# Graph-network layer: edge messages, destination sums, node update and row normalisation

A Trainium2 kernel in raw Bass, and a series of changes to it. Each change is traced through the code, then its result is given.

The kernel runs one graph-network layer over 6,250 nodes of 128 channels. A prologue multiplies `x` into a node table in DRAM and turns the source and destination ids into the per-partition layouts `src_e` and `dst_e`. The main loop takes the edges in pairs of 512-edge groups, four pairs to a body: the sync queue loads `ea` and `ew`, TensorE carries the attributes through `psT`, `psH` and `psE`, ScalarE makes the sigmoid weights `tw`, GpSimd gathers source rows, and VectorE adds messages to those rows and adds windowed sums into `acc`. Blocks of 512 nodes whose sums are complete get a second product and a row normalisation, and a closing branch handles what is left. Each engine runs its own instruction stream, buffers alternate by step, and named semaphores with explicit waits order every hand-over.

## The inputs

The reference program's inputs, by name, type and shape:

~~~text
x: float32 [6250, 128]
src: int32 [106250]
dst: int32 [106250]
edge_attr_64: float32 [106250, 64]
edge_weight: float32 [106250]
L0_gnn_We1: float32 [64, 128]
L0_gnn_be1: float32 [128]
L0_gnn_We2: float32 [128, 128]
L0_gnn_be2: float32 [128]
L0_gnn_Wt: float32 [1, 128]
L0_gnn_bt: float32 [128]
L0_gnn_Wn1: float32 [256, 128]
L0_gnn_bn1: float32 [128]
L0_gnn_Wn2: float32 [128, 128]
L0_gnn_bn2: float32 [128]
~~~

## The kernel

This version passes the check below. Parts that the changes do not touch are left out, as marked.

~~~python
from contextlib import ExitStack
import concourse.bass as bass
from concourse import mybir
ALU = mybir.AluOpType
ACT = mybir.ActivationFunctionType
AX_X = mybir.AxisListType.X
F32 = mybir.dt.float32
BF16 = mybir.dt.bfloat16
I32 = mybir.dt.int32
DVE_ENGINE = mybir.EngineType.DVE
PE_ENGINE = mybir.EngineType.PE
ACT_ENGINE = mybir.EngineType.Activation
SP_ENGINE = mybir.EngineType.SP
P = 128
TILES = 4
GE = TILES * P
SG = 4
SE = SG * GE
W = 64
EPS = 1e-5
NEWTON = 3
NEWTON_START = 0x5f375a86
RSTD_STEPS = 3 + 3 * NEWTON
BT = 4
XCH = 2
RING = 4
PAIR = 2
PE2 = PAIR * GE
EF_LAG, MSG_LAG, H_LAG, SUM_LAG, ADD_LAG, SUPER_LAG = 1, 2, 3, 3, 4, 6
RAW, RAW_BEFORE = 8, 4
ORDER = [0, 2, 1, 3]
SRC_AT = 7
W1, IDS = W + 1, 13
PART = (6, PAIR * TILES - 6)
CLOSE_FROM = 20
FETCH_ROWS, FETCH_STEPS = 13, 10
FETCHED = list(range(17, 98, FETCH_STEPS))
ACT_ROWS, ACT_STEPS, ACT_FROM = 6, 22, 10
ACT_FETCHED = list(range(ACT_FROM + ACT_STEPS, 100, ACT_STEPS))
def gnn_kernel(nc, x, src, dst, edge_attr, edge_weight, We1, be1, We2, be2, Wt, bt, Wn1, bn1, Wn2, bn2, out):
    N, C = x.shape
    E, F = edge_attr.shape
    SUPERS = 1 + E // SE
    G = SUPERS * SG
    SHARED = SUPERS * SE - E
    PAIRS = G // PAIR
    BODY = 4
    SLOTS = PAIR * BODY
    TURNS = SUPERS // 2
    SPAN_TABLES = 4
    SUFFIX_STEPS = next(n for n in range(16) if 1 << n >= SUPERS)
    STEPS = PAIRS + SUPER_LAG - 1
    ROWS = [P, G - P]
    BN = BT * P
    FULL = N // BN
    LAST = N - FULL * BN
    BLOCKS = [(P, BT)] * FULL + [(LAST, 1)]
    CHUNKS = FULL // XCH
    JOBS = BLOCKS + [(P, BT)] * RAW_BEFORE
    ZERO = -(-(N + W) // len(BLOCKS))
# ... lines 61 to 63 left out
    table = nc.dram_tensor("node_table", (N, C), F32).ap()
    spans_dram = nc.dram_tensor("spans_dram", (G, 2), I32).ap()
    with ExitStack() as ctx:
        def sb(name, shape, dt=F32):
            return ctx.enter_context(nc.sbuf_tensor(name, shape, dt))
        def psum(name, shape):
            return ctx.enter_context(nc.psum_tensor(name, shape, F32))
        def sem(name):
            return ctx.enter_context(nc.semaphore(name))
# ... lines 73 to 82 left out
        x_sb = sb("x_sb", [P, len(BLOCKS), BT * C])
        staged_own = sb("staged_own", [P, 3, BT * C])
        raw_own = sb("raw_own", [P, RAW - RAW_BEFORE, GE])
        acc = sb("acc", [P, 2, N + W])
        sums, counts = acc[:, 0, :], acc[:, 1, :]
        zero_c = sb("zero_c", [P, 1])
        src_rows = sb("src_rows", [P, 2, GE], I32)
        dst_rows = sb("dst_rows", [P, 2, GE], I32)
        span_f = sb("span_f", [P, 2, 2])
        span_i = sb("span_i", [P, 2, 2], I32)
        src_e = sb("src_e", [P, G, TILES], I32)
        raw_e = sb("raw_e", [P, RAW, TILES], I32)
        dst_e = sb("dst_e", [P, G, TILES])
# ... lines 96 to 173 left out
        last_pre, last_h = sem("last_pre"), sem("last_h")
        more_first, more_onehot, more_moved, more_hits, more_counted, more_sum, more_added = (
            sem(n) for n in ("more_first", "more_onehot", "more_moved", "more_hits", "more_counted", "more_sum",
                             "more_added"))
        staged, lowest_step, mean_var_ready = sem("staged"), sem("lowest_step"), sem("mean_var_ready")
        end_ps, end_y = sem("end_ps"), sem("end_y")
        mean_var = sb("mean_var", [P, BT + 1, 2])
        var, half, rstd, shift = (sb(n, [P, BT + 1]) for n in ("var", "half", "rstd", "shift"))
        bits = sb("bits", [P, BT + 1], I32)
        class Room:
            def __init__(self, name, rows, n, at, free, bank, sums, counts, y, x_at):
                self.rows, self.bank, self.sums, self.counts, self.y, self.x_at = rows, bank, sums, counts, y, x_at
                self.at = at
# ... lines 187 to 192 left out
        def tiled(a):
            return a.rearrange("p (t c) -> p t c", c=C)
# ... lines 195 to 200 left out
        def by_block(a):
            return a[0:FULL * BN].rearrange("(b p t) c -> p b (t c)", p=P, t=BT), a[FULL * BN:N]
# ... lines 203 to 205 left out
        def wait(eng, semaphore, value):
            if not (isinstance(value, int) and value <= 0):
                eng.wait_ge(semaphore, value)
        def wait_table(eng):
            for r, n in enumerate((RING, RING, len(BLOCKS) - 2 * RING)):
                eng.wait_ge(table_out[r], 16 * n)
        def live(i, k, lag):
            return not isinstance(i, int) or 0 <= i * BODY + k - lag < PAIRS
        def upto(n):
            return min(n, PAIRS) if isinstance(n, int) else n
        def super_at(i, k):
            return i * 2 + (k - SUPER_LAG) // 2
        def super_live(i, k):
            return k % 2 == 0 and (not isinstance(i, int) or 0 <= super_at(i, k) < SUPERS)
        def super_place(k):
            return (k - SUPER_LAG) * PAIR % SLOTS
# ... lines 222 to 261 left out
        STAGE, TILE, Y, SCALE, ROWS_AT = 0, 1, 3, 0, 1
        def count_blocks(eng, name):
            blocks = eng.alloc_register(name)
            eng.reg_mov(blocks, 0)
            return blocks
        def lowest_of(engine, i):
            return nc.values_load(lowest[0:1, bass.ds(i * 2 - 2, 1)], engines=(engine,), min_val=0, max_val=N - 1)
# ... lines 269 to 274 left out
        def widest_of(engine, m):
            return nc.values_load(widest[0:1, bass.ds(m, 1)], engines=(engine,), min_val=0, max_val=N - 1)
        def span_of(engine, g):
            return (nc.values_load(spans[0:1, bass.ds(g, 1), 0], engines=(engine,), min_val=0, max_val=N - 1),
                    nc.values_load(spans[0:1, bass.ds(g, 1), 1], engines=(engine,), min_val=0, max_val=N - 1))
        def least_of(engine, g):
            return nc.values_load_multi_w_load_instructions(
                spans[0:1, bass.ds(g, PAIR), 0], engines=(engine,), min_val=0, max_val=N - 1,
                skip_runtime_bounds_check_because="the least of the group's nodes, which the inputs bound")[1]
        def numbers_of(engine, p, parts):
            g = p * PAIR + PAIR - 1
            return nc.values_load_multi_w_load_instructions(
                src_rows[g % P:g % P + 1, g // P, :].rearrange("a (p j) -> a j p", j=TILES)
                [:, ORDER[TILES - 1], parts.start:parts.stop], engines=(engine,), min_val=0, max_val=N - 1,
                skip_runtime_bounds_check_because="the edge's source node, which the inputs bound")[1]
        def by_group(a):
            return [a[E - SE:E].rearrange("(g e) -> g e", e=GE),
                    a[0:(P - SG) * GE].rearrange("(g e) -> g e", e=GE),
                    a[(P - SG) * GE:(G - SG) * GE].rearrange("(g e) -> g e", e=GE)]
# ... lines 294 to 301 left out
        N_WEIGHTS = len(loads_act) + len(loads_sp)
        @block.sync
        def _(sp):
            def load_x(c):
                sp.dma_start(x_sb[:, c * XCH:(c + 1) * XCH, :],
                             x_blocks[:, c * XCH:(c + 1) * XCH, :]).then_inc(x_in[c], 16)
            def load_rows(tile, a, landed):
                last, first, second = by_group(a)
                for to, of in ((tile[0:SG, 0, :], last), (tile[SG:P, 0, :], first), (tile[0:ROWS[1], 1, :], second)):
                    sp.dma_start(to, of).then_inc(landed, 16)
            def edges_of(n):
                return (E - SE if n < 2 else (n // 2 - 1) * SE) + n % 2 * PE2
            def load_edges(n):
                sp.dma_start(ea[n // 2 % 2][:, n % 2 * PAIR:(n % 2 + 1) * PAIR, :],
                             edge_attr[bass.ds(edges_of(n), PE2), :].rearrange("(g p j) f -> p g (j f)", p=P, j=TILES))\
                    .then_inc(ea_in[n % BODY], 16)
            def load_weights_of(n):
                sp.dma_start(ew[n // 2 % 2][:, n % 2 * PAIR:(n % 2 + 1) * PAIR, :].rearrange("p g e -> p (g e)"),
                             edge_weight[bass.ds(edges_of(n), PE2)].rearrange("(a e) -> a e", a=1).to_broadcast([P, PE2]))\
                    .then_inc(ew_in[n % BODY], 16)
            def load_raw_e(n, a, b):
                part = src[E - SE:E] if a < SG else src[0:SE]
                sp.dma_start(raw_e[:, a:b, :], part.rearrange("(g p j) -> p g j", p=P, j=TILES)
                             [:, a % SG:(b - 1) % SG + 1, :]).then_inc(raw_e_in[n], 16)
            load_raw_e(0, 0, 2)
            for c in range(CHUNKS):
# ... lines 328 to 330 left out
                if c == 3:
                    load_raw_e(2, 4, 8)
                    load_rows(src_rows, src, src_in)
            sp.dma_start(x_sb[0:LAST, FULL, 0:C], x_last).then_inc(x_in[CHUNKS], 16)
            load_rows(dst_rows, dst, dst_in)
            for to, of in loads_sp:
                sp.dma_start(to, of).then_inc(weights_in, 16)
            for b, (rows, n) in enumerate(BLOCKS):
                sp.wait_ge(table_ready, b + 1)
                sp.dma_start(table_blocks[:, b, :] if b < FULL else table_last,
                             table_sb[b][0:rows, 0:n * C]).then_inc(table_out[min(b // RING, 2)], 16)
# ... lines 342 to 345 left out
            load_weights_of(1)
            sp.wait_ge(span_ready, 2)
            for r in range(2):
                sp.dma_start(spans_dram[r * P:r * P + ROWS[r], :], span_i[0:ROWS[r], r, :]).then_inc(span_out, 16)
            load_edges(2)
            load_edges(3)
            sp.wait_ge(span_out, 32)
            sp.dma_start(spans[:, :, :], spans_dram.rearrange("(a g) k -> a g k", a=1)).then_inc(spans_in, 16)
            for to, of in loads_late:
                sp.dma_start(to, of).then_inc(late_in, 16)
            load_weights_of(2)
            load_weights_of(3)
            def fetch_rows(n):
# ... lines 359 to 361 left out
                if f == 0 and at == 0:
                    wait_table(sp)
                if at == 0 and f > 1:
                    sp.wait_ge(placed, f - 1)
                parts = range(at * FETCH_ROWS, min((at + 1) * FETCH_ROWS, P))
                rows = numbers_of(SP_ENGINE, FETCHED[f], parts)
# ... lines 368 to 370 left out
            for n in range(BODY, PAIRS):
                sp.wait_ge(eaT_ps, n - BODY + 1)
                load_edges(n)
                if n == BODY:
                    sp.wait_ge(src_in, 48)
                fetch_rows(n)
                sp.wait_ge(tw_ready, n - BODY + 1)
                load_weights_of(n)
            sp.wait_ge(last.y_done, 1)
            sp.dma_start(out_last, x_sb[0:LAST, FULL, 0:C]).then_inc(y_out, 16)
        @block.gpsimd
        def _(pool):
            pool.memset(ident[:, :], 0.0).then_inc(ident_ready, 1)
            pool.wait_ge(ident_ready, 1)
            pool.affine_select(out=ident[:, :], in_=ident[:, :], compare_op=ALU.not_equal, fill=1.0,
                               base=0, pattern=[[-1, P]], channel_multiplier=1).then_inc(ident_ready, 1)
            pool.iota(window_ids[:, :], pattern=[[1, W]], base=0, channel_multiplier=0,
                      allow_small_or_imprecise_dtypes=True).then_inc(window_ids_ready, 1)
            pool.iota(split_ids[:, :, :], pattern=[[IDS, W1 // IDS], [1, IDS + 1]], base=0, channel_multiplier=0,
                      allow_small_or_imprecise_dtypes=True).then_inc(window_ids_ready, 1)
            pool.memset(zero_c[:, :], 0.0).then_inc(zero_ready, 1)
            def gather_rows(to, rows, index, landed, by=16):
                pool.indirect_dma_start(to, None, rows, bass.IndirectOffsetOnAxis(index, 0)).then_inc(landed, by)
            for g in range(RAW):
                if g % 2 == 0 and g <= SG:
                    pool.wait_ge(raw_e_in[g // 2], 16)
                for t in range(TILES):
                    gather_rows(raw_rows[g][:, t * C:(t + 1) * C], x, raw_e[:, g, ORDER[t]:ORDER[t] + 1], raw_in[g])
            pool.wait_ge(src_e_ready, 2)
            wait_table(pool)
            for p in range(RAW // PAIR, PAIRS):
                if p >= CLOSE_FROM:
                    pool.wait_ge(pre_ready, p - 1)
                    pool.nop(nofuse=True)
                elif p >= RAW // PAIR + BODY:
                    pool.wait_ge(pre_ready, p - (BODY - 1))
                    pool.nop(nofuse=True)
                for q in range(PAIR):
                    for t in range(TILES):
                        if p in FETCHED + ACT_FETCHED and q * TILES + t == PAIR * TILES - 1:
                            continue
                        if p < PAIRS - 1:
                            landed = gather_in[p % BODY][0 if q * TILES + t < PART[0] else 1]
                        else:
                            landed = last_gather_in[0 if q == 0 else 1 + t]
                        gather_rows(gathered[:, p % BODY * PAIR + q, t * C:(t + 1) * C], table,
                                    src_e[:, p * PAIR + q, t:t + 1], landed,
                                    32 if p in FETCHED + ACT_FETCHED and q * TILES + t == PAIR * TILES - 2 else 16)
        @block.scalar
        def _(act):
            for to, of in loads_first:
                act.dma_start(to, of).then_inc(wn1_in, 16)
            for to, of in loads_act:
                act.dma_start(to, of).then_inc(weights_in, 16)
            act.wait_ge(zero_ready, 1)
            nc.scalar.activation(shift[:, 0:1], zero_c[:, :], ACT.Sigmoid).then_inc(full.y_done, 1)
            def zero_counts(b):
                at = slice(b * ZERO, min(N + W, (b + 1) * ZERO))
                nc.scalar.activation(counts[:, at], zero_c[:, :].to_broadcast([P, at.stop - at.start]), ACT.Copy)\
                    .then_inc(tables_zero, 1)
            for b, (rows, n) in enumerate(JOBS):
                act.wait_ge(xT_ps, b + 1)
                wait(act, table_ps, b - (RING - 1))
                nc.scalar.activation(xT[:, b % RING, 0:n, 0:rows],
                                     xT_banks[b % 2].rearrange("p (t n) -> p t n", t=BT)[:, 0:n, 0:rows],
                                     ACT.Copy).then_inc(xT_ready, 1)
                if b < len(BLOCKS):
                    zero_counts(b)
# ... lines 439 to 441 left out
            def copy_sums(g, k):
                act.wait_ge(sum_ps, g + 1)
                nc.scalar.activation(found[:, k % BODY, :, 0, :], pair_sums, ACT.Copy).then_inc(sums_ready, 1)
            def place_rows(p):
                act.wait_ge(pre_ready, p - (BODY - 1))
                to = gathered[:, p % BODY * PAIR + PAIR - 1, (TILES - 1) * C:TILES * C]
                if p in FETCHED:
                    f = FETCHED.index(p)
                    act.wait_ge(rows_in[f % 2], (f // 2 + 1) * (16 * P))
                    nc.scalar.activation(to, fetched[:, f % 2, :], ACT.Copy).then_inc(placed, 1)
                else:
                    f = ACT_FETCHED.index(p)
                    act.wait_ge(act_rows_in[f % 2], (f // 2 + 1) * (16 * P))
                    nc.scalar.activation(to, act_fetched[:, f % 2, :], ACT.Copy).then_inc(act_placed, 1)
            def fetch_rows(s):
                f, at = divmod(s - ACT_FROM, ACT_STEPS)
# ... lines 458 to 469 left out
            def relu(at):
                return nc.scalar.activation(at, at, ACT.Relu)
# ... lines 472 to 478 left out
            def copy_raw(n):
                act.wait_ge(raw_xT_ps, n + 1)
                nc.scalar.activation(raw_xT, raw_bank, ACT.Copy).then_inc(raw_xT_ready, 1)
            def step(i, k):
# ... lines 483 to 498 left out
                if live(i, k, 0):
                    act.wait_ge(eaT_ps, s + 1)
                    nc.scalar.activation(eaT[:, k % 2, :], psT[:, :], ACT.Copy).then_inc(eaT_ready, 1)
                if s < RAW - RAW_BEFORE - 1:
                    copy_raw(s)
# ... lines 504 to 516 left out
                        relu_h1(s)
                if s == RAW - RAW_BEFORE - 2:
                    copy_raw(s + 1)
            def weigh(s):
                act.wait_ge(ew_in[s % BODY], s // BODY * 16 + 16)
                wait(act, efw_ready, s - 1)
                nc.scalar.activation(
                    tw[:, s % 2, :].rearrange("c (o i m) -> c o i m", o=2, i=2),
                    ew[s // 2 % 2][:, s % 2 * PAIR:(s % 2 + 1) * PAIR, :]
                    .rearrange("c q (p i o) -> c o i (q p)", i=2, o=2),
                    ACT.Sigmoid, bias=bt_c[:, :], scale=wt_c[:, :]).then_inc(tw_ready, 1)
            def relu_h1(s):
                act.wait_ge(h1_ps, s + 1)
                nc.scalar.activation(h1[:, s % 2, :], psH[:, :, :].rearrange("p r e -> p (r e)"), ACT.Relu,
                                     bias=be1_c[:, :]).then_inc(h1_ready, 1)
            def copy_tiles(t):
                nc.scalar.activation(y_rows[:, t:t + 2, :].rearrange("p t c -> p (t c)"), y_ps, ACT.Copy)\
                    .then_inc(y_copied, 1)
            def make_rows(room, b, tiles):
                act.wait_ge(room.shift_ready, b + 1)
                act.nop(nofuse=True)
                for t in tiles:
                    nc.scalar.activation(room.x_at(b, t, 1).rearrange("p a c -> p (a c)"), room.y[:, t, :],
                                         ACT.Identity, bias=shift[:, t:t + 1], scale=rstd[:, t:t + 1])\
                        .then_inc(room.y_done, 1)
            def make_block(b):
                make_rows(full, b, range(BT))
                store_block(b)
            def store_block(b):
                act.wait_ge(full.y_done, b * BT + (BT + full.free))
                act.dma_start(out_blocks[:, bass.ds(b, 1), :], x_sb[:, bass.ds(b, 1), :]).then_inc(y_out, 16)
            def stage(b):
                for to, of in ((staged_counts, counts), (staged_sums, sums)):
                    nc.scalar.activation(to.rearrange("c (t p) -> c t p", t=BT),
                                         of[:, bass.ds(b * BN, BN)].rearrange("c (p t) -> c t p", t=BT), ACT.Copy)\
                        .then_inc(staged, 1)
            def finish(i, k):
                if k == STAGE and 1 <= i <= TURNS:
                    low["before"] = low.get("now")
                if k == STAGE and 1 <= i < TURNS:
                    act.wait_ge(acc_added, (i * BODY - ADD_LAG + 1) * PAIR)
                    low["now"] = lowest_of(ACT_ENGINE, i)
                    finish_one(act, act_staged, low["now"], stage, True)
                if k == ROWS_AT and 2 <= i <= TURNS:
                    finish_one(act, blocks, low["before"], make_block, True)
            low = {}
            straight_line(act, step, finish)
            b = act.snap(blocks, min_val=0, max_val=FULL)
            with act.If(b < FULL):
                b = act.snap(blocks, min_val=0, max_val=FULL - 1)
                make_rows(full, b, range(BT // 2))
                store_block(b)
                with act.If(b < FULL - 1):
                    with act.Fori(b + 1, FULL) as b:
                        make_block(b)
            act.wait_ge(y_out, 16 * (FULL + 1))
        @block.tensor
        def _(pe):
            def transpose_ids(a, b):
                rows = ids_f[0:ROWS[b], a, b, :].rearrange("g (p j) -> g j p", j=TILES)
                for q, j in enumerate(ORDER):
                    mm = nc.tensor.transpose(ids_banks[a][b][:, q * P:q * P + ROWS[b]], rows[:, j, :],
                                             ident[0:ROWS[b], 0:ROWS[b]])
                mm.then_inc((src_ps, dst_ps)[a], 1)
            def transpose_x(b):
                rows, n = JOBS[b]
                if b >= len(BLOCKS):
                    pe.wait_ge(raw_in[b - len(BLOCKS)], 16 * TILES)
                elif b % XCH == 0:
                    pe.wait_ge(x_in[b // XCH], 16)
                wait(pe, xT_ready, b - 1)
                of = x_sb[0:rows, b, :] if b < len(BLOCKS) else raw_rows[b - len(BLOCKS)]
                for q in range(n):
                    mm = nc.tensor.transpose(xT_banks[b % 2][:, q * P:q * P + rows],
                                             of[:, q * C:(q + 1) * C], ident[0:rows, 0:rows])
                mm.then_inc(xT_ps, 1)
            def multiply_x(b):
                rows, n = JOBS[b]
                pe.wait_ge(xT_ready, b + 1)
                wait(pe, table_ready, b - 3)
                for q in range(n):
                    mm = nc.tensor.matmul(table_banks[b % 4][0:rows, q * P:(q + 1) * P], xT[:, b % RING, q, 0:rows],
                                          wn1[:, 0, :], start=True, stop=True)
                mm.then_inc(table_ps, 1)
            pe.wait_ge(ident_ready, 2)
            for b in range(2):
# ... lines 603 to 620 left out
            def more_windows(m, s, k, wide):
                with pe.If(wide >= W):
# ... lines 623 to 627 left out
                    for q in range(SG):
                        lo, hi = span_of(PE_ENGINE, m * SG + q)
                        with pe.If(hi - lo >= W):
                            with pe.Fori(lo + W, hi + 1, W):
# ... lines 632 to 634 left out
                                for t in range(TILES):
                                    mm = nc.tensor.matmul(psE[:, 0, 0:W],
                                                          h[:, super_place(k) + q, t * C:(t + 1) * C],
                                                          onehot_more[:, t, :], start=(t == 0), stop=(t == TILES - 1))
                                mm.then_inc(more_sum, 1)
                                pe.wait_ge(more_added, n)
            def multiply_tile(rows, room, at, bank):
                nc.tensor.matmul(bank, room.sums[:, at], wn2[:, :], start=True, stop=False)
                return nc.tensor.matmul(bank, room.counts[:, at], bn2_all[:, :], start=False, stop=True)
            def node_tiles(b, t):
                if t == 0:
                    pe.wait_ge(staged, b * 2 + 2)
                    pe.nop(nofuse=True)
                for q in range(2):
                    mm = multiply_tile(P, full, slice((t + q) * P, (t + q + 1) * P), y_ps[:, q * C:(q + 1) * C])
                if t + 2 == BT:
                    mm.then_inc(full.y_ps, 1)
            def add_up_both(to, k, q, t):
                hot = onehot[:, (k - SUM_LAG) % 2, :, 0:W].rearrange("p (a t) w -> p t a w", a=PAIR)[:, t, :, :]
                return nc.tensor.matmul(to, h[:, (k - SUM_LAG) % BODY * PAIR + q, t * C:(t + 1) * C], hot,
                                        start=(t == 0), stop=(t == TILES - 1))
            def step(i, k):
# ... lines 657 to 664 left out
                    pe.wait_ge(late_in, 32)
                if live(i, k, 0):
                    wait(pe, eaT_ready, s)
                    pe.wait_ge(ea_in[k], i * 16 + 16)
                    for q in range(PAIR):
                        for a in range(2):
                            mm = nc.tensor.transpose(psT[:, (a * PAIR + q) * P:(a * PAIR + q + 1) * P],
                                                     ea[k // 2][:, k % 2 * PAIR + q, a * P:(a + 1) * P], ident[:, :])
                    mm.then_inc(eaT_ps, 1)
                if raw and k < 3:
                    raw_transposes(k)
                if raw and k == 0:
                    pe.wait_ge(dst_moved, 2)
# ... lines 678 to 683 left out
                if live(i, k, MSG_LAG):
                    g = s - MSG_LAG
                    if isinstance(i, int) and g == PAIRS - 1:
                        pe.wait_ge(pre_ready, PAIRS - 1)
                    if raw and k == MSG_LAG:
                        pe.wait_ge(dst_e_ready, 2)
                    pe.wait_ge(efw_ready, g + 1)
                    for q in range(PAIR):
                        for t in range(TILES):
                            of = slice((t * PAIR + q) * P, (t * PAIR + q + 1) * P)
                            mm = nc.tensor.matmul(psM[:, q, t * P:(t + 1) * P], efw[:, (k - MSG_LAG) % 2, of],
                                                  wn1[:, 1, :], start=True, stop=True)
                    mm.then_inc(msg_ps, 1)
                if raw and k == SUM_LAG:
                    pe.wait_ge(raw_ready, RAW - RAW_BEFORE)
                if late_sums:
                    sums_step(i, k, s)
                if live(i, k, 0):
# ... lines 702 to 705 left out
                    for a in range(2):
                        mm = nc.tensor.matmul(psH[:, a, :], we1[a * F:(a + 1) * F, :],
                                              eaT[a * F:(a + 1) * F, k % 2, :], start=True, stop=True)
                    mm.then_inc(h1_ps, 1)
                if raw and k in (0, 2):
                    raw_product(k)
                if live(i, k, EF_LAG):
# ... lines 713 to 717 left out
                    for r in range(2):
                        mm = nc.tensor.matmul(psE[:, r, :], we2[:, :], h1[:, (k - EF_LAG) % 2, r * GE:(r + 1) * GE],
                                              start=True, stop=True)
                    mm.then_inc(ef_ps, 1)
                if raw and k == 1:
                    raw_product(1)
# ... lines 724 to 759 left out
            def follow_gathers(s, part):
                p = s - MSG_LAG
                if isinstance(p, int) and RAW // PAIR <= p < PAIRS - 1:
                    pe.wait_ge(gather_in[p % BODY][part], p // BODY * (16 * PART[part]))
            def raw_transposes(n):
                pe.wait_ge(raw_in[RAW_BEFORE + n], 16 * TILES)
                wait(pe, raw_ready, n)
                for q in range(TILES):
                    mm = nc.tensor.transpose(raw_bank[:, q * P:(q + 1) * P],
                                             raw_rows[RAW_BEFORE + n][:, q * C:(q + 1) * C], ident[:, :])
                mm.then_inc(raw_xT_ps, 1)
            def raw_product(n):
                pe.wait_ge(raw_xT_ready, n + 1)
                for q in range(TILES):
                    mm = nc.tensor.matmul(raw_bank[:, q * P:(q + 1) * P], raw_xT[:, q * P:(q + 1) * P],
                                          wn1[:, 0, :], start=True, stop=True)
                mm.then_inc(raw_ps, 1)
            def finish(i, k):
                pass
            def finish_all(b):
                pe.wait_ge(staged, b * 2 + 2)
                pe.nop(nofuse=True)
                for q in range(BT):
                    at = slice(q * P, (q + 1) * P)
                    mm = multiply_tile(P, full, at, full.bank[:, at])
                mm.then_inc(full.y_ps, 1)
            def end():
                if checked[PE_ENGINE]:
                    multiply_counts()
                pe.wait_ge(last_pre, 1 + TILES)
                pe.wait_ge(acc_added, G)
                nc.tensor.matmul(last.bank[0:LAST, 0:C], sums[:, FULL * BN:N], wn2[:, :], start=False, stop=True)\
                    .then_inc(last.y_ps, 1)
                b = pe.snap(blocks, min_val=0, max_val=FULL)
                with pe.If(b < FULL):
                    b = pe.snap(blocks, min_val=0, max_val=FULL - 1)
                    pe.wait_ge(staged, b * 2 + 2)
                    pe.nop(nofuse=True)
                    for t in range(BT):
                        nc.tensor.matmul(end_banks[t], staged_sums[:, t * P:(t + 1) * P], wn2[:, :],
                                         start=False, stop=True).then_inc(end_ps if t < BT - 1 else full.y_ps, 1)
                    with pe.If(b < FULL - 1):
                        with pe.Fori(b + 1, FULL) as b:
                            finish_all(b)
            low = {}
            main_loop(pe, PE_ENGINE, step, finish, end, {})
        @block.vector
        def _(dve):
            def cast(a, rows, b, done):
                nc.vector.tensor_copy(ids_f[0:ROWS[b], a, b, :], rows[0:ROWS[b], b, :]).then_inc(done, 1)
            def spread(ids, a, b, ready):
                nc.vector.tensor_copy(ids[:, b * P:b * P + ROWS[b], :].rearrange("p g q -> p q g"),
                                      ids_banks[a][b].rearrange("p (q g) -> p q g", q=TILES)[:, :, 0:ROWS[b]])\
                    .then_inc(ready, 1)
            def find_spans(b):
                for n, op in enumerate((ALU.min, ALU.max)):
                    nc.vector.tensor_reduce(span_f[0:ROWS[b], b, n:n + 1], ids_f[0:ROWS[b], 1, b, :], AX_X, op)\
                        .then_inc(span_found, 1)
            def move_ids(b):
                nc.vector.tensor_scalar(ids_f[0:ROWS[b], 1, b, :], ids_f[0:ROWS[b], 1, b, :],
                                        span_f[0:ROWS[b], b, 0:1], None, ALU.subtract).then_inc(dst_shifted, 1)
            def add_bias(to, bank):
                rows, n = to.shape[0], to.shape[1] // C
                return nc.vector.tensor_tensor(
                    tiled(to), tiled(bank[0:rows, 0:n * C]),
                    bn1_all[0:rows, :].rearrange("p (a c) -> p a c", a=1).to_broadcast([rows, n, C]), ALU.add)
            def add_bias_of(b):
                rows, n = JOBS[b]
                dve.wait_ge(table_ps, b + 1)
                add_bias(table_sb[b][0:rows, 0:n * C] if b < len(BLOCKS) else raw_rows[b - len(BLOCKS)],
                         table_banks[b % 4]).then_inc(table_ready, 1)
# ... lines 831 to 885 left out
            def dst_of(g):
                return dst_e[:, bass.ds(g, 1), :].rearrange("p a t -> p (a t)")
            def find_hits(to, dst_at):
                tiles = to.shape[1]
                return nc.vector.tensor_tensor(
                    to, window_ids[:, :].rearrange("p (a w) -> p a w", a=1).to_broadcast([P, tiles, W]),
                    dst_at.rearrange("p (t a) -> p t a", a=1).to_broadcast([P, tiles, W]), ALU.is_equal)
            def add_tiles(to, hot):
                return nc.vector.tensor_reduce(to, hot.rearrange("p t w -> p w t"), AX_X, ALU.add)
            def add_at(to, lo, what):
                at = to[:, bass.ds(lo, W)]
                return nc.vector.tensor_tensor(at, at, what, ALU.add)
            def add_found(lo, place, q):
                at = acc[:, :, bass.ds(lo, W)]
                return nc.vector.tensor_tensor(at, at, found[:, place, q, :, :], ALU.add)
# ... lines 901 to 929 left out
            def make_pre(to, of, rows):
                return nc.vector.tensor_tensor(to, of, rows, ALU.add)
# ... lines 932 to 1056 left out
            def add_sums(g, q, of):
                dve.wait_ge(acc_added, g * PAIR + q)
                add_at(sums, last_lows[g][q], of).then_inc(acc_added, 1)
            def pre_tile(at, t):
                of = slice(t * C, (t + 1) * C)
                dve.wait_ge(last_gather_in[1 + t], 16)
                make_pre(h[:, at, of], psM[:, 1, of], gathered[:, at, of]).then_inc(last_pre, 1)
            def add_raw_bias(n):
                dve.wait_ge(raw_ps, n + 1)
                add_bias(raw_rows[RAW_BEFORE + n], raw_bank).then_inc(raw_ready, 1)
            blocks = count_blocks(dve, "dve_blocks")
            def stage_one(b, to, of):
                nc.vector.tensor_copy(to.rearrange("c (t p) -> c t p", t=BT),
                                      of[:, bass.ds(b * BN, BN)].rearrange("c (p t) -> c t p", t=BT))\
                    .then_inc(staged, 1)
            def stage(b):
                stage_one(b, staged_counts, counts)
                stage_one(b, staged_sums, sums)
# ... lines 1075 to 1080 left out
            def make_y(room, b, n, product):
                nc.vector.scalar_tensor_tensor(room.y, room.x_at(b, 0, n), 2.0, product,
                                               ALU.mult, ALU.add).then_inc(room.y_ready, 1)
                dve.wait_ge(room.y_ready, b + 1)
                dve.nop(nofuse=True)
                for t in range(n):
                    nc.vector.bn_stats(room.stats[:, t, :], room.y[:, t, :]).then_inc(room.stats_ready, 1)
            def moments(room, b, n):
                dve.wait_ge(room.stats_ready, b * n + n)
                dve.nop(nofuse=True)
                for t in range(n):
                    nc.vector.bn_aggr(mean_var[0:room.rows, room.at, :][:, t, :], room.stats[:, t, :])\
                        .then_inc(room.moments_ready, 1)
                dve.wait_ge(room.moments_ready, b * n + n)
            def start_scale(room, b, at):
                nc.vector.tensor_scalar(var[0:room.rows, at], mean_var[0:room.rows, at, 1], EPS, None, ALU.add)\
                    .then_inc(room.rstd_step, 1)
                dve.wait_ge(room.rstd_step, b * RSTD_STEPS + 1)
                nc.vector.tensor_scalar(bits[0:room.rows, at], var[0:room.rows, at].bitcast(I32), 1, None,
                                        ALU.logical_shift_right).then_inc(room.rstd_step, 1)
                dve.wait_ge(room.rstd_step, b * RSTD_STEPS + 2)
                nc.vector.tensor_scalar(rstd[0:room.rows, at].bitcast(I32), bits[0:room.rows, at], -1.0,
                                        float(NEWTON_START), ALU.mult, ALU.add).then_inc(room.rstd_step, 1)
            def newton(room, b, at, n):
                before = b * RSTD_STEPS + (3 + 3 * n)
                to, own, x = half[0:room.rows, at], rstd[0:room.rows, at], var[0:room.rows, at]
                dve.wait_ge(room.rstd_step, before)
                nc.vector.tensor_tensor(to, own, x, ALU.mult).then_inc(room.rstd_step, 1)
                dve.wait_ge(room.rstd_step, before + 1)
                nc.vector.scalar_tensor_tensor(to, to, -0.5, own, ALU.mult, ALU.mult).then_inc(room.rstd_step, 1)
                dve.wait_ge(room.rstd_step, before + 2)
                nc.vector.scalar_tensor_tensor(own, to, 1.5, own, ALU.add, ALU.mult).then_inc(room.rstd_step, 1)
            def find_shift(room, b, at):
                dve.wait_ge(room.rstd_step, b * RSTD_STEPS + RSTD_STEPS)
                nc.vector.scalar_tensor_tensor(shift[0:room.rows, at], mean_var[0:room.rows, at, 0], -1.0,
                                               rstd[0:room.rows, at], ALU.mult, ALU.mult).then_inc(room.shift_ready, 1)
            def scale(room, b, at):
                start_scale(room, b, at)
                for m in range(NEWTON):
                    newton(room, b, at, m)
                find_shift(room, b, at)
            def make_row(room, b, t):
                nc.vector.tensor_scalar(room.x_at(b, t, 1), room.y[:, t:t + 1, :],
                                        rstd[0:room.rows, room.at][:, t:t + 1], shift[0:room.rows, room.at][:, t:t + 1],
                                        ALU.mult, ALU.add).then_inc(room.y_done, 1)
            def block_y(b):
                dve.wait_ge(y_copied, b * 2 + 2)
                dve.nop(nofuse=True)
                make_y(full, b, BT, y_rows)
            def block_scale(b):
                moments(full, b, BT)
                scale(full, b, full.at)
            low = {}
            def finish(i, k):
                if k == SCALE and not (isinstance(i, int) and not 2 <= i <= TURNS):
                    finish_one(dve, blocks, lowest_of(DVE_ENGINE, i - 1), block_scale, True)
                if k == STAGE and not (isinstance(i, int) and not 1 <= i < TURNS):
                    low["now"] = lowest_of(DVE_ENGINE, i)
                if k == Y and not (isinstance(i, int) and not 1 <= i < TURNS):
                    finish_one(dve, blocks, low["now"], block_y, False)
            def y_of(b):
                dve.wait_ge(full.y_ps, b + 1)
                dve.nop(nofuse=True)
                make_y(full, b, BT, tiled(full.bank[:, :]))
            def end_tile(b, t):
                return nc.vector.scalar_tensor_tensor(full.y[:, t:t + 1, :], full.x_at(b, t, 1), 2.0,
                                                      tiled(end_banks[t]), ALU.mult, ALU.add)
            def last_y():
                dve.wait_ge(last.y_ps, 1)
                make_y(last, 0, 1, tiled(last.bank[0:LAST, 0:C]))
                moments(last, 0, 1)
            def finish_all(b):
                stage(b)
                y_of(b)
                moments(full, b, BT)
                scale(full, b, full.at)
            def end():
                dve.wait_ge(acc_added, G)
                b = dve.snap(blocks, min_val=0, max_val=FULL)
                with dve.If(b < FULL):
                    b = dve.snap(blocks, min_val=0, max_val=FULL - 1)
                    stage_one(b, staged_sums, sums)
                    last_y()
                    for t in range(BT + 1):
                        if t < BT - 1:
                            dve.wait_ge(end_ps, t + 1)
                            end_tile(b, t).then_inc(end_y, 1)
                        elif t == BT - 1:
                            dve.wait_ge(full.y_ps, b + 1)
                            dve.nop(nofuse=True)
                            end_tile(b, t).then_inc(full.y_ready, 1)
                        if t == BT:
                            dve.wait_ge(full.y_ready, b + 1)
                            dve.nop(nofuse=True)
                        elif t:
                            dve.wait_ge(end_y, t)
                        if t:
                            nc.vector.bn_stats(full.stats[:, t - 1, :], full.y[:, t - 1, :]).then_inc(full.stats_ready, 1)
                    moments(full, b, BT)
                    scale(full, b, slice(0, BT + 1))
                    dve.wait_ge(full.shift_ready, b + 1)
                    dve.nop(nofuse=True)
                    make_row(last, 0, 0)
                    for t in range(BT // 2, BT):
                        make_row(full, b, t)
                    with dve.If(b < FULL - 1):
                        with dve.Fori(b + 1, FULL) as b:
                            dve.wait_ge(full.y_done, b * BT + full.free)
                            dve.nop(nofuse=True)
                            finish_all(b)
# ... lines 1191 to 1196 left out
_INS = ['x', 'src', 'dst', 'edge_attr_64', 'edge_weight', 'L0_gnn_We1', 'L0_gnn_be1', 'L0_gnn_We2', 'L0_gnn_be2',
        'L0_gnn_Wt', 'L0_gnn_bt', 'L0_gnn_Wn1', 'L0_gnn_bn1', 'L0_gnn_Wn2', 'L0_gnn_bn2']
_OUT = ((6250, 128), 'float32')
def kernel(**inputs):
# ... lines 1201 to 1206 left out
    for name in _INS:
        a = _np.ascontiguousarray(inputs[name])
        arrays[f"in_{name}"] = a
        args.append(nc.dram_tensor(f"in_{name}", a.shape, _mybir.dt.from_np(a.dtype), kind="ExternalInput").ap())
    shape, dtype = _OUT
    args.append(nc.dram_tensor("out_y", shape, _mybir.dt.from_np(_np.dtype(dtype)), kind="ExternalOutput").ap())
# ... lines 1213 to 1216 left out
~~~

## The check

Each version is built for the chip and then run in the instruction-level simulator with its race detector on. The run must end, and the outputs must be finite and agree with the reference within bounds. A version can fail by a data race (a PSUM bank conflict among them), a semaphore race, a deadlock, NaN or inf, wrong values, a read of memory that it has not written, or a refusal by the build. The simulator fills memory that was never written with NaN and refuses most reads of bytes that still belong to an earlier tile.

## Change 1, to the kernel above

~~~diff
--- before.py
+++ after.py
@@ -21,6 +21,7 @@
 NEWTON = 3
 NEWTON_START = 0x5f375a86
 RSTD_STEPS = 3 + 3 * NEWTON
+ROOT_BY = 8.0 / 3.0
 BT = 4
 XCH = 2
 RING = 4
@@ -86,6 +87,7 @@
         acc = sb("acc", [P, 2, N + W])
         sums, counts = acc[:, 0, :], acc[:, 1, :]
         zero_c = sb("zero_c", [P, 1])
+        eps_c, eps_root = sb("eps_c", [P, 1]), sb("eps_root", [P, 1])
         src_rows = sb("src_rows", [P, 2, GE], I32)
         dst_rows = sb("dst_rows", [P, 2, GE], I32)
         span_f = sb("span_f", [P, 2, 2])
@@ -177,6 +179,7 @@
                              "more_added"))
         staged, lowest_step, mean_var_ready = sem("staged"), sem("lowest_step"), sem("mean_var_ready")
         end_ps, end_y = sem("end_ps"), sem("end_y")
+        end_staged, end_root, end_step = sem("end_staged"), sem("end_root"), sem("end_step")
         mean_var = sb("mean_var", [P, BT + 1, 2])
         var, half, rstd, shift = (sb(n, [P, BT + 1]) for n in ("var", "half", "rstd", "shift"))
         bits = sb("bits", [P, BT + 1], I32)
@@ -388,6 +391,7 @@
                       allow_small_or_imprecise_dtypes=True).then_inc(window_ids_ready, 1)
             pool.iota(split_ids[:, :, :], pattern=[[IDS, W1 // IDS], [1, IDS + 1]], base=0, channel_multiplier=0,
                       allow_small_or_imprecise_dtypes=True).then_inc(window_ids_ready, 1)
+            pool.memset(eps_c[:, :], ROOT_BY * ROOT_BY * EPS).then_inc(zero_ready, 1)
             pool.memset(zero_c[:, :], 0.0).then_inc(zero_ready, 1)
             def gather_rows(to, rows, index, landed, by=16):
                 pool.indirect_dma_start(to, None, rows, bass.IndirectOffsetOnAxis(index, 0)).then_inc(landed, by)
@@ -422,7 +426,7 @@
                 act.dma_start(to, of).then_inc(wn1_in, 16)
             for to, of in loads_act:
                 act.dma_start(to, of).then_inc(weights_in, 16)
-            act.wait_ge(zero_ready, 1)
+            act.wait_ge(zero_ready, 2)
             nc.scalar.activation(shift[:, 0:1], zero_c[:, :], ACT.Sigmoid).then_inc(full.y_done, 1)
             def zero_counts(b):
                 at = slice(b * ZERO, min(N + W, (b + 1) * ZERO))
@@ -550,6 +554,10 @@
                     nc.scalar.activation(to.rearrange("c (t p) -> c t p", t=BT),
                                          of[:, bass.ds(b * BN, BN)].rearrange("c (p t) -> c t p", t=BT), ACT.Copy)\
                         .then_inc(staged, 1)
+            def stage_half(b):
+                nc.scalar.activation(staged_sums.rearrange("c (t p) -> c t p", t=BT)[:, BT // 2:BT, :],
+                                     sums[:, bass.ds(b * BN, BN)].rearrange("c (p t) -> c t p", t=BT)[:, BT // 2:BT, :],
+                                     ACT.Copy).then_inc(end_staged, 1)
             def finish(i, k):
                 if k == STAGE and 1 <= i <= TURNS:
                     low["before"] = low.get("now")
@@ -564,6 +572,13 @@
             b = act.snap(blocks, min_val=0, max_val=FULL)
             with act.If(b < FULL):
                 b = act.snap(blocks, min_val=0, max_val=FULL - 1)
+                nc.scalar.activation(eps_root[:, :], eps_c[:, :], ACT.Sqrt)
+                act.wait_ge(acc_added, G)
+                stage_half(b)
+                act.wait_ge(full.moments_ready, b * BT + BT)
+                act.nop(nofuse=True)
+                nc.scalar.activation(half[:, :], mean_var[:, :, 1], ACT.Sqrt, bias=eps_c[:, :],
+                                     scale=ROOT_BY * ROOT_BY).then_inc(end_root, 1)
                 make_rows(full, b, range(BT // 2))
                 store_block(b)
                 with act.If(b < FULL - 1):
@@ -796,6 +811,8 @@
                     pe.wait_ge(staged, b * 2 + 2)
                     pe.nop(nofuse=True)
                     for t in range(BT):
+                        if t == BT // 2:
+                            pe.wait_ge(end_staged, 1)
                         nc.tensor.matmul(end_banks[t], staged_sums[:, t * P:(t + 1) * P], wn2[:, :],
                                          start=False, stop=True).then_inc(end_ps if t < BT - 1 else full.y_ps, 1)
                     with pe.If(b < FULL - 1):
@@ -1119,6 +1136,22 @@
                 for m in range(NEWTON):
                     newton(room, b, at, m)
                 find_shift(room, b, at)
+            def end_scale(b):
+                nc.vector.tensor_scalar(var[:, :], mean_var[:, :, 1], EPS, None, ALU.add).then_inc(end_step, 1)
+                dve.wait_ge(end_root, 1)
+                nc.vector.reciprocal(rstd[:, :], half[:, :]).then_inc(end_step, 1)
+                dve.wait_ge(end_step, 2)
+                nc.vector.scalar_tensor_tensor(half[:, :], rstd[:, :], ROOT_BY * ROOT_BY, var[:, :], ALU.mult, ALU.mult)\
+                    .then_inc(end_step, 1)
+                dve.wait_ge(end_step, 3)
+                nc.vector.tensor_tensor(half[:, :], half[:, :], rstd[:, :], ALU.mult).then_inc(end_step, 1)
+                dve.wait_ge(end_step, 4)
+                nc.vector.scalar_tensor_tensor(half[:, :], half[:, :], -10.0 / 3.0, half[:, :], ALU.add, ALU.mult)\
+                    .then_inc(end_step, 1)
+                dve.wait_ge(end_step, 5)
+                nc.vector.scalar_tensor_tensor(rstd[:, :], half[:, :], 5.0, rstd[:, :], ALU.add, ALU.mult)\
+                    .then_inc(full.rstd_step, RSTD_STEPS)
+                find_shift(full, b, slice(0, BT + 1))
             def make_row(room, b, t):
                 nc.vector.tensor_scalar(room.x_at(b, t, 1), room.y[:, t:t + 1, :],
                                         rstd[0:room.rows, room.at][:, t:t + 1], shift[0:room.rows, room.at][:, t:t + 1],
@@ -1159,7 +1192,10 @@
                 b = dve.snap(blocks, min_val=0, max_val=FULL)
                 with dve.If(b < FULL):
                     b = dve.snap(blocks, min_val=0, max_val=FULL - 1)
-                    stage_one(b, staged_sums, sums)
+                    nc.vector.tensor_copy(
+                        staged_sums.rearrange("c (t p) -> c t p", t=BT)[:, 0:BT // 2, :],
+                        sums[:, bass.ds(b * BN, BN)].rearrange("c (p t) -> c t p", t=BT)[:, 0:BT // 2, :])\
+                        .then_inc(staged, 1)
                     last_y()
                     for t in range(BT + 1):
                         if t < BT - 1:
@@ -1177,7 +1213,7 @@
                         if t:
                             nc.vector.bn_stats(full.stats[:, t - 1, :], full.y[:, t - 1, :]).then_inc(full.stats_ready, 1)
                     moments(full, b, BT)
-                    scale(full, b, slice(0, BT + 1))
+                    end_scale(b)
                     dve.wait_ge(full.shift_ready, b + 1)
                     dve.nop(nofuse=True)
                     make_row(last, 0, 0)
~~~

The change replaces the closing block's Newton steps with a ScalarE square root and a VectorE polynomial in `end_scale`, and splits its `staged_sums` copy between both engines. Two things are to be checked: whether each matmul into `end_banks` reads `staged_sums` columns that `staged` or `end_staged` already covers, and whether all of `mean_var[:, :, 1]` is written before the `Sqrt` into `half` reads it.

VectorE's closing `tensor_copy` writes columns 0 to 255 of `staged_sums` and adds 1 to `staged`, the count that the full-width `stage_one` gave. ScalarE's `stage_half` writes columns 256 to 511 and adds 1 to `end_staged`. Both follow a wait for `acc_added` at `G`. TensorE waits for `staged` at `b * 2 + 2` before t = 0 and 1, and for `end_staged` at 1 before t = 2 and 3, so each matmul reads covered columns.

`mean_var[:, :, 1]` is 128 partitions by 5 columns. VectorE ends `moments(last, 0, 1)` with a wait, then runs `moments(full, b, BT)`, whose fourth `bn_aggr` brings `full.moments_ready` to `b * BT + BT`, the number ScalarE awaits before the `Sqrt`. Rows past `LAST` = 106 are written too: the passing `scale(full, b, slice(0, BT + 1))` read them straight after the same `moments`, with no wait on another engine between, so their write precedes those aggregations. `end_scale` waits for `end_root`, and at h = 1 its factor h² − 10h/3 + 5 is 8/3, which cancels `ROOT_BY`.

Verdict: it passes the check.

Result: the version passed the check.

## Change 2, on top of change 1

~~~diff
--- before.py
+++ after.py
@@ -391,7 +391,6 @@
                       allow_small_or_imprecise_dtypes=True).then_inc(window_ids_ready, 1)
             pool.iota(split_ids[:, :, :], pattern=[[IDS, W1 // IDS], [1, IDS + 1]], base=0, channel_multiplier=0,
                       allow_small_or_imprecise_dtypes=True).then_inc(window_ids_ready, 1)
-            pool.memset(eps_c[:, :], ROOT_BY * ROOT_BY * EPS).then_inc(zero_ready, 1)
             pool.memset(zero_c[:, :], 0.0).then_inc(zero_ready, 1)
             def gather_rows(to, rows, index, landed, by=16):
                 pool.indirect_dma_start(to, None, rows, bass.IndirectOffsetOnAxis(index, 0)).then_inc(landed, by)
@@ -426,7 +425,7 @@
                 act.dma_start(to, of).then_inc(wn1_in, 16)
             for to, of in loads_act:
                 act.dma_start(to, of).then_inc(weights_in, 16)
-            act.wait_ge(zero_ready, 2)
+            act.wait_ge(zero_ready, 1)
             nc.scalar.activation(shift[:, 0:1], zero_c[:, :], ACT.Sigmoid).then_inc(full.y_done, 1)
             def zero_counts(b):
                 at = slice(b * ZERO, min(N + W, (b + 1) * ZERO))
~~~

The change removes GpSimd's memset of `eps_c` and lowers ScalarE's wait on `zero_ready` from 2 to 1. Two things are to be checked: whether a `zero_ready` count of 1 means that `zero_c` is written, and whether `eps_c` is written before the two `Sqrt` activations read it.

`pool.memset(zero_c[:, :], 0.0).then_inc(zero_ready, 1)` stays, and the increment that the diff deletes belonged to the memset of `eps_c`. Two increments become one, and `act.wait_ge(zero_ready, 1)` asks for one. That one comes from the write of `zero_c`, so the `Sigmoid` and `zero_counts` behind the wait read written memory.

`eps_c` entered with the version it starts from. The lines added there name it four times: its allocation, the GpSimd memset, the input of the `Sqrt` into `eps_root`, and the `bias=eps_c[:, :]` of the `Sqrt` into `half`. Only the memset wrote it, and the memset is gone. Inside `with act.If(b < FULL):` ScalarE's first activation, `nc.scalar.activation(eps_root[:, :], eps_c[:, :], ACT.Sqrt)`, reads 128 values that nothing wrote.

The biased `Sqrt` stands behind two more waits, so the first read is the one met. On a chip the result would be at risk as well: whatever bytes the bias held would pass through `half` into `rstd` and the output rows.

Verdict: it reads memory that it has not written, or goes out of bounds.

Result: the version read memory that it had not written, or went out of bounds.

~~~text
RuntimeError: Attempt to read data for sbuf tensor eps_c (id: 24) accessed memory that's uninitialized
~~~

## Change 3, to the kernel above

~~~diff
--- before.py
+++ after.py
@@ -35,8 +35,8 @@
 CLOSE_FROM = 20
 FETCH_ROWS, FETCH_STEPS = 13, 10
 FETCHED = list(range(17, 98, FETCH_STEPS))
-ACT_ROWS, ACT_STEPS, ACT_FROM = 6, 22, 10
-ACT_FETCHED = list(range(ACT_FROM + ACT_STEPS, 100, ACT_STEPS))
+ACT_ROWS, ACT_STEPS, ACT_FROM = 8, 16, 6
+ACT_FETCHED = list(range(ACT_FROM + ACT_STEPS, 103, ACT_STEPS))
 def gnn_kernel(nc, x, src, dst, edge_attr, edge_weight, We1, be1, We2, be2, Wt, bt, Wn1, bn1, Wn2, bn2, out):
     N, C = x.shape
     E, F = edge_attr.shape
@@ -284,7 +284,7 @@
         def numbers_of(engine, p, parts):
             g = p * PAIR + PAIR - 1
             return nc.values_load_multi_w_load_instructions(
-                src_rows[g % P:g % P + 1, g // P, :].rearrange("a (p j) -> a j p", j=TILES)
+                src_rows[g % P:g % P + 1, g // P, :].rearrange("a (j p) -> a j p", j=TILES)
                 [:, ORDER[TILES - 1], parts.start:parts.stop], engines=(engine,), min_val=0, max_val=N - 1,
                 skip_runtime_bounds_check_because="the edge's source node, which the inputs bound")[1]
         def by_group(a):
@@ -312,9 +312,13 @@
             def edges_of(n):
                 return (E - SE if n < 2 else (n // 2 - 1) * SE) + n % 2 * PE2
             def load_edges(n):
-                sp.dma_start(ea[n // 2 % 2][:, n % 2 * PAIR:(n % 2 + 1) * PAIR, :],
-                             edge_attr[bass.ds(edges_of(n), PE2), :].rearrange("(g p j) f -> p g (j f)", p=P, j=TILES))\
-                    .then_inc(ea_in[n % BODY], 16)
+                of = edge_attr[bass.ds(edges_of(n), PE2), :]
+                to = ea[n // 2 % 2][:, n % 2 * PAIR:(n % 2 + 1) * PAIR, :]
+                if n < RAW // PAIR:
+                    sp.dma_start(to, of.rearrange("(g p j) f -> p g (j f)", p=P, j=TILES)).then_inc(ea_in[n % BODY], 16)
+                else:
+                    sp.dma_start(to.rearrange("p g (j f) -> p (g j) f", j=TILES),
+                                 of.rearrange("(t p) f -> p t f", p=P)).then_inc(ea_in[n % BODY], 16)
             def load_weights_of(n):
                 sp.dma_start(ew[n // 2 % 2][:, n % 2 * PAIR:(n % 2 + 1) * PAIR, :].rearrange("p g e -> p (g e)"),
                              edge_weight[bass.ds(edges_of(n), PE2)].rearrange("(a e) -> a e", a=1).to_broadcast([P, PE2]))\
@@ -520,11 +524,18 @@
             def weigh(s):
                 act.wait_ge(ew_in[s % BODY], s // BODY * 16 + 16)
                 wait(act, efw_ready, s - 1)
-                nc.scalar.activation(
-                    tw[:, s % 2, :].rearrange("c (o i m) -> c o i m", o=2, i=2),
-                    ew[s // 2 % 2][:, s % 2 * PAIR:(s % 2 + 1) * PAIR, :]
-                    .rearrange("c q (p i o) -> c o i (q p)", i=2, o=2),
-                    ACT.Sigmoid, bias=bt_c[:, :], scale=wt_c[:, :]).then_inc(tw_ready, 1)
+                of = ew[s // 2 % 2][:, s % 2 * PAIR:(s % 2 + 1) * PAIR, :]
+                to = tw[:, s % 2, :]
+                if s < RAW // PAIR:
+                    to = to.rearrange("c (o q i p) -> c q o i p", o=2, q=PAIR, i=2)
+                    of = of.rearrange("c q (p i o) -> c q o i p", i=2, o=2)
+                    parts = [(to[:, q, :, :, :], of[:, q, :, :, :]) for q in range(PAIR)]
+                else:
+                    parts = [(to.rearrange("c (o m p) -> c o m p", o=2, p=P),
+                              of.rearrange("c q (i o p) -> c o (q i) p", i=2, o=2))]
+                for to, of in parts:
+                    made = nc.scalar.activation(to, of, ACT.Sigmoid, bias=bt_c[:, :], scale=wt_c[:, :])
+                made.then_inc(tw_ready, 1)
             def relu_h1(s):
                 act.wait_ge(h1_ps, s + 1)
                 nc.scalar.activation(h1[:, s % 2, :], psH[:, :, :].rearrange("p r e -> p (r e)"), ACT.Relu,
@@ -577,6 +588,11 @@
                 for q, j in enumerate(ORDER):
                     mm = nc.tensor.transpose(ids_banks[a][b][:, q * P:q * P + ROWS[b]], rows[:, j, :],
                                              ident[0:ROWS[b], 0:ROWS[b]])
+                if a == 1 and b == 0:
+                    rows = ids_f[0:RAW, a, b, :].rearrange("g (p j) -> g j p", j=TILES)
+                    for q, j in enumerate(ORDER):
+                        mm = nc.tensor.transpose(ids_banks[a][b][:, q * P:q * P + RAW], rows[:, j, :],
+                                                 ident[0:RAW, 0:RAW])
                 mm.then_inc((src_ps, dst_ps)[a], 1)
             def transpose_x(b):
                 rows, n = JOBS[b]
@@ -668,7 +684,7 @@
                     pe.wait_ge(ea_in[k], i * 16 + 16)
                     for q in range(PAIR):
                         for a in range(2):
-                            mm = nc.tensor.transpose(psT[:, (a * PAIR + q) * P:(a * PAIR + q + 1) * P],
+                            mm = nc.tensor.transpose(psT[:, (q * 2 + a) * P:(q * 2 + a + 1) * P],
                                                      ea[k // 2][:, k % 2 * PAIR + q, a * P:(a + 1) * P], ident[:, :])
                     mm.then_inc(eaT_ps, 1)
                 if raw and k < 3:
@@ -690,7 +706,8 @@
                     pe.wait_ge(efw_ready, g + 1)
                     for q in range(PAIR):
                         for t in range(TILES):
-                            of = slice((t * PAIR + q) * P, (t * PAIR + q + 1) * P)
+                            at = t // 2 * (PAIR * 2) + q * 2 + t % 2
+                            of = slice(at * P, (at + 1) * P)
                             mm = nc.tensor.matmul(psM[:, q, t * P:(t + 1) * P], efw[:, (k - MSG_LAG) % 2, of],
                                                   wn1[:, 1, :], start=True, stop=True)
                     mm.then_inc(msg_ps, 1)
~~~

The change moves later edge attributes, weights and `numbers_of` to consecutive-edge order, groups the blocks of `psT`, `tw` and `efw` by `q`, and retimes ScalarE's row fetches. Two things are to be checked: whether the message index `at` matches the new `psT` and `tw` block order, and whether `transpose_ids` gives `src_e` and `dst_e` the edge order of `ea` for every group.

The transposes now write block 2q + a of `psT`, so block 4r + 2q + a of `psE` holds tile j = 2a + r of group q. `weigh` writes tile 2i + o to block 4o + 2q + i, the same order. `at` is 4(t // 2) + 2q + t % 2, so r = t // 2, a = t % 2, and j runs 0, 2, 1, 3 with t, which is `ORDER`. The message index matches.

`transpose_ids` still takes `rows` as `"g (p j) -> g j p"`, so partition p of tile j gets edge 4p + j in every group. The added branch uses the same pattern over the first 8 groups and writes the same ids again. Groups 0 to 7 agree, because `load_edges` keeps `(g p j)` for n below 4.

From n = 4 on, `ea` and `tw` hold edge 128j + p. In group 8, tile 2, partition 5, the message comes from edge 261, while `src_e` and `dst_e` name the ends of edge 22. GpSimd gathers the row for edge 22, and edge 261's message is added to it and summed into edge 22's destination node, so the output is wrong.

Verdict: it gives wrong values.

Result: the version gave wrong values.

~~~text
output 0 (6250, 128): relative error 1.558e-01 (under 2e-2 is asked for); farthest at (5178, 57): -1.9856640100479126 for -0.8078636527061462
~~~

## Change 4, to the kernel above

~~~diff
--- before.py
+++ after.py
@@ -35,8 +35,8 @@
 CLOSE_FROM = 20
 FETCH_ROWS, FETCH_STEPS = 13, 10
 FETCHED = list(range(17, 98, FETCH_STEPS))
-ACT_ROWS, ACT_STEPS, ACT_FROM = 6, 22, 10
-ACT_FETCHED = list(range(ACT_FROM + ACT_STEPS, 100, ACT_STEPS))
+ACT_ROWS, ACT_STEPS, ACT_FROM = 8, 16, 6
+ACT_FETCHED = list(range(ACT_FROM + ACT_STEPS, 103, ACT_STEPS))
 def gnn_kernel(nc, x, src, dst, edge_attr, edge_weight, We1, be1, We2, be2, Wt, bt, Wn1, bn1, Wn2, bn2, out):
     N, C = x.shape
     E, F = edge_attr.shape
@@ -284,7 +284,7 @@
         def numbers_of(engine, p, parts):
             g = p * PAIR + PAIR - 1
             return nc.values_load_multi_w_load_instructions(
-                src_rows[g % P:g % P + 1, g // P, :].rearrange("a (p j) -> a j p", j=TILES)
+                src_rows[g % P:g % P + 1, g // P, :].rearrange("a (j p) -> a j p", j=TILES)
                 [:, ORDER[TILES - 1], parts.start:parts.stop], engines=(engine,), min_val=0, max_val=N - 1,
                 skip_runtime_bounds_check_because="the edge's source node, which the inputs bound")[1]
         def by_group(a):
@@ -312,9 +312,13 @@
             def edges_of(n):
                 return (E - SE if n < 2 else (n // 2 - 1) * SE) + n % 2 * PE2
             def load_edges(n):
-                sp.dma_start(ea[n // 2 % 2][:, n % 2 * PAIR:(n % 2 + 1) * PAIR, :],
-                             edge_attr[bass.ds(edges_of(n), PE2), :].rearrange("(g p j) f -> p g (j f)", p=P, j=TILES))\
-                    .then_inc(ea_in[n % BODY], 16)
+                of = edge_attr[bass.ds(edges_of(n), PE2), :]
+                to = ea[n // 2 % 2][:, n % 2 * PAIR:(n % 2 + 1) * PAIR, :]
+                if n < RAW // PAIR:
+                    sp.dma_start(to, of.rearrange("(g p j) f -> p g (j f)", p=P, j=TILES)).then_inc(ea_in[n % BODY], 16)
+                else:
+                    sp.dma_start(to.rearrange("p g (j f) -> p (g j) f", j=TILES),
+                                 of.rearrange("(t p) f -> p t f", p=P)).then_inc(ea_in[n % BODY], 16)
             def load_weights_of(n):
                 sp.dma_start(ew[n // 2 % 2][:, n % 2 * PAIR:(n % 2 + 1) * PAIR, :].rearrange("p g e -> p (g e)"),
                              edge_weight[bass.ds(edges_of(n), PE2)].rearrange("(a e) -> a e", a=1).to_broadcast([P, PE2]))\
@@ -520,11 +524,18 @@
             def weigh(s):
                 act.wait_ge(ew_in[s % BODY], s // BODY * 16 + 16)
                 wait(act, efw_ready, s - 1)
-                nc.scalar.activation(
-                    tw[:, s % 2, :].rearrange("c (o i m) -> c o i m", o=2, i=2),
-                    ew[s // 2 % 2][:, s % 2 * PAIR:(s % 2 + 1) * PAIR, :]
-                    .rearrange("c q (p i o) -> c o i (q p)", i=2, o=2),
-                    ACT.Sigmoid, bias=bt_c[:, :], scale=wt_c[:, :]).then_inc(tw_ready, 1)
+                of = ew[s // 2 % 2][:, s % 2 * PAIR:(s % 2 + 1) * PAIR, :]
+                to = tw[:, s % 2, :]
+                if s < RAW // PAIR:
+                    to = to.rearrange("c (o q i p) -> c q o i p", o=2, q=PAIR, i=2)
+                    of = of.rearrange("c q (p i o) -> c q o i p", i=2, o=2)
+                    parts = [(to[:, q, :, :, :], of[:, q, :, :, :]) for q in range(PAIR)]
+                else:
+                    parts = [(to.rearrange("c (o m p) -> c o m p", o=2, p=P),
+                              of.rearrange("c q (i o p) -> c o (q i) p", i=2, o=2))]
+                for to, of in parts:
+                    made = nc.scalar.activation(to, of, ACT.Sigmoid, bias=bt_c[:, :], scale=wt_c[:, :])
+                made.then_inc(tw_ready, 1)
             def relu_h1(s):
                 act.wait_ge(h1_ps, s + 1)
                 nc.scalar.activation(h1[:, s % 2, :], psH[:, :, :].rearrange("p r e -> p (r e)"), ACT.Relu,
@@ -573,10 +584,15 @@
         @block.tensor
         def _(pe):
             def transpose_ids(a, b):
-                rows = ids_f[0:ROWS[b], a, b, :].rearrange("g (p j) -> g j p", j=TILES)
+                rows = ids_f[0:ROWS[b], a, b, :].rearrange("g (j p) -> g j p", j=TILES)
                 for q, j in enumerate(ORDER):
                     mm = nc.tensor.transpose(ids_banks[a][b][:, q * P:q * P + ROWS[b]], rows[:, j, :],
                                              ident[0:ROWS[b], 0:ROWS[b]])
+                if a == 1 and b == 0:
+                    rows = ids_f[0:RAW, a, b, :].rearrange("g (p j) -> g j p", j=TILES)
+                    for q, j in enumerate(ORDER):
+                        mm = nc.tensor.transpose(ids_banks[a][b][:, q * P:q * P + RAW], rows[:, j, :],
+                                                 ident[0:RAW, 0:RAW])
                 mm.then_inc((src_ps, dst_ps)[a], 1)
             def transpose_x(b):
                 rows, n = JOBS[b]
@@ -668,7 +684,7 @@
                     pe.wait_ge(ea_in[k], i * 16 + 16)
                     for q in range(PAIR):
                         for a in range(2):
-                            mm = nc.tensor.transpose(psT[:, (a * PAIR + q) * P:(a * PAIR + q + 1) * P],
+                            mm = nc.tensor.transpose(psT[:, (q * 2 + a) * P:(q * 2 + a + 1) * P],
                                                      ea[k // 2][:, k % 2 * PAIR + q, a * P:(a + 1) * P], ident[:, :])
                     mm.then_inc(eaT_ps, 1)
                 if raw and k < 3:
~~~

The change moves later edge attributes, weights and ids to consecutive-edge order, groups the blocks of `psT` and `tw` by `q`, and retimes ScalarE's row fetches. Two things are to be checked: whether `transpose_ids` leaves the first `RAW` groups' `dst_e` in the order of `raw_e`, and whether the message slice `t * PAIR + q` of `efw` names the block holding that `q` and `t`.

The first loop in `transpose_ids` reads `(j p)` for all groups. For `a == 1 and b == 0` four more transposes read `(p j)` and overwrite columns `q * P` to `q * P + RAW` of the same bank, the first 8 groups. The increment of `dst_ps` is on the last of them, and the Trainium skill's page "TensorE: Matmul & The Clock Gate" states that matmuls complete in program order. So `dst_e` of groups 0 to 7 holds edge 4p + j, the order in which `load_raw_e` fills `raw_e`. Gathers through `src_e` begin at pair 4, so its first groups need no such copy.

The transposes write block 2q + a of `psT`, and `tw` follows, so `efw` holds tile 2a + r of group q in block 4r + 2q + a. The slice `t * PAIR + q` with t = 2r + a names block 4r + 2a + q. For q = 0, t = 1 that is block 2, group 1's tile 0; for q = 1, t = 0 it is block 1, group 0's tile 2. Four of eight message products in every pair take the other group's edges, and the sums put them on the wrong nodes.

Verdict: it gives wrong values.

Result: the version gave wrong values.

~~~text
output 0 (6250, 128): relative error 1.064e-01 (under 2e-2 is asked for); farthest at (4968, 67): -0.4355579614639282 for 0.43618810176849365
~~~
